# A change to a kernel

A Trainium2 kernel in Tile for eight cores. Each change is traced through the code before it is run; then its result is given, and at the end why.

## The inputs

From the reference program:

~~~python
kernel_name = 'mk_seq_postln_d1_jaxref_r8_6c5482'
~~~

The reference program's inputs, by name, type and shape, before any split over the cores:

~~~text
L0_attn_x: bfloat16 [32, 256, 128]
L0_attn_W_attn: bfloat16 [384, 128]
L0_attn_W_proj: bfloat16 [128, 128]
L0_attn_lora_attn_A: bfloat16 [128, 64]
L0_attn_lora_attn_B: bfloat16 [64, 384]
L0_attn_lora_proj_A: bfloat16 [128, 64]
L0_attn_lora_proj_B: bfloat16 [64, 128]
L0_attn_bn_gamma: bfloat16 [384]
L0_attn_bn_beta: bfloat16 [384]
L0_ffn_router_ln_scale: bfloat16 [128]
L0_ffn_router_ln_bias: bfloat16 [128]
L0_ffn_router_w: bfloat16 [8, 128]
L0_ffn_router_b: bfloat16 [8]
L0_ffn_expert_ln_scale: bfloat16 [8, 128]
L0_ffn_expert_ln_bias: bfloat16 [8, 128]
L0_ffn_w1: bfloat16 [8, 512, 128]
L0_ffn_b1: bfloat16 [8, 512]
L0_ffn_w2: bfloat16 [8, 128, 512]
L0_ffn_b2: bfloat16 [8, 128]
~~~

## The kernel

This version passes the check below.

~~~python
import contextlib
import concourse.bass as bass
import concourse.tile as tile
from concourse import mybir
from concourse.libnrt import PhysicalAddress, get_dma_mask_from_physical, logical_to_physical_core_id
F32 = mybir.dt.float32
BF = mybir.dt.bfloat16
ACT = mybir.ActivationFunctionType
OP = mybir.AluOpType
AX = mybir.AxisListType
ENG = mybir.EngineType
GROUP = [list(range(8))]
AXES = ("core_a", "core_b", "hbm")
SH = 0.25
def input_shard_spec():
    return {
        "L0_attn_x": (AXES, None, None),
        "L0_ffn_w1": (AXES, None, None),
        "L0_ffn_w2": (AXES, None, None),
        "L0_ffn_b1": (AXES, None),
        "L0_ffn_expert_ln_scale": (AXES, None),
        "L0_ffn_expert_ln_bias": (AXES, None),
    }
def kernel(tc, ins, outs):
    nc = tc.nc
    out = outs[0]
    V, S, P, T, D = nc.vector, nc.scalar, nc.gpsimd, nc.tensor, nc.sync
    with (
        tc.sbuf_pool(name="const", bufs=1) as cp,
        tc.sbuf_pool(name="work", bufs=3) as wp,
        tc.psum_pool(name="pf", bufs=4, reuse_waits="tile") as pf,
        tc.psum_pool(name="ph", bufs=2, reuse_waits="tile") as ph,
    ):
        def p1(shape, dt=F32):
            return pf.tile(shape, dt, name="p1")
        def p2(shape, dt=F32):
            return ph.tile(shape, dt, name="p2")
        rows = cp.tile([40, 128], BF, name="rows")
        V.memset(rows[:], 0.0)
        la = cp.tile([128, 64], BF, name="la")
        D.dma_start(out=la[:], in_=ins["L0_attn_lora_attn_A"][:, :])
        xt = cp.tile([128, 8, 128], BF, name="xt")
        D.dma_start(out=xt[:].rearrange("p (b q) c -> p b (q c)", q=2),
                    in_=ins["L0_attn_x"][:, :, :].rearrange("b (p q) c -> p b (q c)", q=2))
        wa = cp.tile([128, 3, 128], BF, name="wa")
        D.dma_start(out=wa[:].rearrange("p g c -> p (g c)"),
                    in_=ins["L0_attn_W_attn"][:, :].rearrange("(p g) c -> p (g c)", g=3))
        lb = cp.tile([64, 3, 128], BF, name="lb")
        D.dma_start(out=lb[:], in_=ins["L0_attn_lora_attn_B"][:, :].rearrange("r (m c) -> r m c", m=3))
        D.dma_start(out=rows[0:3, :], in_=ins["L0_attn_bn_gamma"][:].rearrange("(g d) -> g d", d=128))
        D.dma_start(out=rows[3:6, :], in_=ins["L0_attn_bn_beta"][:].rearrange("(g d) -> g d", d=128))
        D.dma_start(out=rows[32:33, :], in_=ins["L0_ffn_expert_ln_scale"][:, :])
        D.dma_start(out=rows[33:34, :], in_=ins["L0_ffn_expert_ln_bias"][:, :])
        w1n = cp.tile([128, 4, 128], BF, name="w1n")
        D.dma_start(out=w1n[:].rearrange("h k c -> h (k c)"),
                    in_=ins["L0_ffn_w1"][0, :, :].rearrange("(h k) c -> h (k c)", k=4))
        lpa = cp.tile([128, 64], BF, name="lpa")
        D.dma_start(out=lpa[:], in_=ins["L0_attn_lora_proj_A"][:, :])
        wpj = cp.tile([128, 128], BF, name="wpj")
        D.dma_start(out=wpj[:], in_=ins["L0_attn_W_proj"][:, :])
        lpb = cp.tile([64, 128], BF, name="lpb")
        D.dma_start(out=lpb[:], in_=ins["L0_attn_lora_proj_B"][:, :])
        b1r = cp.tile([1, 512], BF, name="b1r")
        D.dma_start(out=b1r[:], in_=ins["L0_ffn_b1"][:, :])
        w2n = cp.tile([128, 512], BF, name="w2n")
        D.dma_start(out=w2n[:], in_=ins["L0_ffn_w2"][0, :, :])
        frow = cp.tile([18, 128], BF, name="frow")
        D.dma_start(out=frow[0:1, :], in_=ins["L0_ffn_router_ln_scale"][:].rearrange("(g d) -> g d", d=128))
        D.dma_start(out=frow[1:2, :], in_=ins["L0_ffn_router_ln_bias"][:].rearrange("(g d) -> g d", d=128))
        D.dma_start(out=frow[2:10, :], in_=ins["L0_ffn_router_w"][:, :])
        D.dma_start(out=frow[10:18, :], in_=ins["L0_ffn_b2"][:, :])
        rb = cp.tile([1, 8], BF, name="rb")
        D.dma_start(out=rb[:], in_=ins["L0_ffn_router_b"][:].rearrange("(o e) -> o e", o=1))
        S.preload_act_table_set("natural_log_exp_and_others")
        wz = cp.tile([128, 512], BF, name="wz")
        V.memset(wz[:], 0.0)
        idb = cp.tile([128, 128], BF, name="idb")
        V.memset(idb[:], 0.0)
        P.affine_select(out=idb[:], in_=idb[:], compare_op=OP.not_equal, fill=1.0, base=0,
                        pattern=[[-1, 128]], channel_multiplier=1)
        idf = cp.tile([128, 128], F32, name="idf")
        V.memset(idf[:], 0.0)
        P.affine_select(out=idf[:], in_=idf[:], compare_op=OP.not_equal, fill=1.0, base=0,
                        pattern=[[-1, 128]], channel_multiplier=1)
        cen = cp.tile([128, 128], BF, name="cen")
        P.tensor_scalar(out=cen[:], in0=idf[:], scalar1=-1.0 / 128.0, scalar2=None, op0=OP.add)
        oneb = cp.tile([128, 1], BF, name="oneb")
        V.memset(oneb[:], 1.0)
        avg = cp.tile([128, 1], BF, name="avg")
        V.memset(avg[:], 1.0 / 128)
        one1 = cp.tile([1, 128], BF, name="one1")
        V.memset(one1[:], 1.0)
        sel1 = cp.tile([1, 128], BF, name="sel1")
        V.memset(sel1[:], 1.0 / (128 * SH))
        ex = cp.tile([128, 4], F32, name="ex")
        V.memset(ex[:], -0.5)
        eps5 = cp.tile([128, 1], F32, name="eps5")
        V.memset(eps5[:], 1e-5)
        msk = cp.tile([128, 2, 2, 128], BF, name="msk")
        V.memset(msk[:], 0.0)
        for q in range(2):
            for q2 in range(2):
                P.affine_select(out=msk[:, q, q2, :], in_=msk[:, q, q2, :], compare_op=OP.is_ge, fill=-1e30,
                                base=-1 if (q, q2) == (0, 1) else 0, pattern=[[-1, 128]], channel_multiplier=1)
        onef = cp.tile([128, 1], F32, name="onef")
        V.memset(onef[:], 1.0)
        def t_(shape, dt, name):
            return cp.tile(shape, dt, name=name)
        wmtb = t_([128, 3, 128], BF, "wmtb")
        at = t_([64, 128], BF, "at")
        gh = t_([128, 128], BF, "gh")
        gl = t_([128, 128], BF, "gl")
        sq = t_([128, 3, 128], F32, "sq")
        gsh = t_([128, 1], BF, "gsh")
        gsl = t_([128, 1], BF, "gsl")
        stt = t_([128, 6], F32, "stt")
        sta = t_([128, 8, 6], F32, "sta")
        xT = t_([128, 1024], BF, "xT")
        w1T = t_([128, 512], BF, "w1T")
        wpk = t_([128, 1024], BF, "wpk")
        wall = t_([128, 8, 1024], BF, "wall")
        colv = t_([128, 40], F32, "colv")
        dcol = t_([128, 1], F32, "dcol")
        dcs = t_([128, 1], F32, "dcs")
        dB = t_([128, 128], BF, "dB")
        gk = t_([128, 5], F32, "gk")
        kr = t_([128, 1024], BF, "kr")
        qr = t_([128, 1024], BF, "qr")
        qs = t_([128, 1024], BF, "qs")
        vr = t_([128, 1024], BF, "vr")
        rraw = t_([128, 128], BF, "rraw")
        bvb = t_([128, 1], BF, "bvb")
        brow = t_([1, 128], BF, "brow")
        acT = t_([64, 128], BF, "acT")
        wmc = t_([128, 128], BF, "wmc")
        rmb = t_([128, 128], BF, "rmb")
        xm = t_([128, 8, 1], F32, "xm")
        colf = t_([128, 18], F32, "colf")
        rwT = t_([128, 8], F32, "rwT")
        rwh = t_([128, 8], BF, "rwh")
        rwl = t_([128, 8], BF, "rwl")
        rc = t_([128, 1], F32, "rc")
        rcb = t_([128, 128], F32, "rcb")
        rbb = t_([128, 1, 8], F32, "rbb")
        b2t = t_([128, 8], BF, "b2t")
        b2c = t_([8, 128], BF, "b2c")
        mom = t_([128, 6], F32, "mom")
        m2 = t_([128, 3], F32, "m2")
        var = t_([128, 3], F32, "var")
        lnv = t_([128, 3], F32, "lnv")
        rsd = t_([128, 3], F32, "rsd")
        sc = t_([128, 1], F32, "sc")
        mg = t_([128, 2], F32, "mg")
        t1 = t_([128, 1], F32, "t1")
        tt = t_([128, 1], F32, "tt")
        av = t_([128, 1], F32, "av")
        vv_ = t_([128, 8, 128], BF, "vv_")
        xc = t_([128, 8, 128], F32, "xc")
        u = t_([128, 8, 128], F32, "u")
        ss = t_([128, 8], F32, "ss")
        xhb = t_([128, 1024], BF, "xhb")
        xhl = t_([128, 1024], BF, "xhl")
        acc = t_([128, 8, 128], F32, "acc")
        y = t_([128, 8, 128], BF, "y")
        sp, nm, pr, sm, ri, prT, va, r1, xh, rs0, gt, gTs, hts, o_ps, lgs, prT_ps, gb = ({} for _ in range(17))
        def spin(n, wu):
            for _ in range(n):
                T.matmul(wu, lhsT=wz[:, :128], rhs=wz[:], start=True, stop=True)
        def scale_q(b, eng):
            bs = slice(b * 256, (b + 1) * 256)
            eng.tensor_scalar(out=qs[:, bs], in0=qr[:, bs], scalar1=sc[:], scalar2=tt[:], op0=OP.mult, op1=OP.add)
        def scores(b, qq=(0, 1)):
            t0 = b * 256
            for q in qq:
                T.matmul(sp[b, q], lhsT=idb[:], rhs=msk[:, q, :, :].rearrange("p a b -> p (a b)"),
                         start=True, stop=False)
                T.matmul(sp[b, q], lhsT=qs[:, t0 + q * 128:t0 + (q + 1) * 128], rhs=kr[:, t0:t0 + 256],
                         start=False, stop=True)
        def peak(b, q=None, s_p=None):
            if b not in nm:
                nm[b] = t_([128, 2], F32, f"nm{b}")
            if q is None:
                V.tensor_reduce(out=nm[b][:], in_=s_p, axis=AX.X, op=OP.max, negate=True)
            else:
                V.tensor_reduce(out=nm[b][:, q:q + 1], in_=sp[b, q], axis=AX.X, op=OP.max, negate=True)
        def exps(b, qq=(0, 1)):
            if b not in pr:
                pr[b] = t_([128, 2, 256], BF, f"pr{b}")
                sm[b] = t_([128, 2], F32, f"sm{b}")
            for q in qq:
                S.activation(pr[b][:, q, :], sp[b, q], ACT.Exp, bias=nm[b][:, q:q + 1],
                             accum_out=sm[b][:, q:q + 1])
        def values(lo, hi, copy):
            n = 2 * (hi - lo)
            v_p = p1([128, n, 128])
            T.matmul(v_p[:], lhsT=one1[:], rhs=brow[:].rearrange("o (n d) -> o n d", n=1).to_broadcast([1, n, 128]),
                     start=True, stop=False)
            for j in range(2 * lo, 2 * hi):
                T.matmul(v_p[:, j - 2 * lo, :], lhsT=vr[:, j * 128:(j + 1) * 128], rhs=rmb[:], start=False,
                         stop=(j == 2 * hi - 1))
            return lambda: copy(vv_[:, 2 * lo:2 * hi, :], v_p[:])
        def turn(b):
            z = p1([128, 2, 256], BF)
            prT_ps[b] = z
            for q in range(2):
                turn_q(b, q, z[:, q, :])
        def turn_q(b, q, dst):
            for q2 in range(2):
                T.transpose(dst[:, q2 * 128:(q2 + 1) * 128], pr[b][:, q, q2 * 128:(q2 + 1) * 128], idb[:])
        def turned(b):
            prT[b] = t_([128, 2, 256], BF, f"prT{b}")
            V.tensor_copy(prT[b][:], prT_ps[b][:])
        def attend(b, o_=None):
            if o_ is not None:
                o_ps[b] = [o_[0][:], o_[1][:]]
            else:
                o_p = p1([128, 2, 128])
                o_ps[b] = [o_p[:, q, :] for q in range(2)]
            for q in range(2):
                for q2 in range(2):
                    T.matmul(o_ps[b][q], lhsT=prT[b][:, q, q2 * 128:(q2 + 1) * 128], rhs=vv_[:, 2 * b + q2, :],
                             start=(q2 == 0), stop=(q2 == 1))
        def residual(b):
            ri[b] = t_([128, 2], F32, f"ri{b}")
            V.reciprocal(ri[b][:], sm[b][:])
            for q in range(2):
                j = 2 * b + q
                V.scalar_tensor_tensor(out=u[:, j, :], in0=o_ps[b][q], scalar=ri[b][:, q:q + 1], in1=xc[:, j, :],
                                       op0=OP.mult, op1=OP.add)
        def squares(b, act=()):
            for q in range(2):
                j = 2 * b + q
                us = wp.tile([128, 128], F32, name="us")
                if q in act:
                    S.activation(us[:], u[:, j, :], ACT.Square, accum_out=ss[:, j:j + 1])
                else:
                    V.tensor_tensor_reduce(out=us[:], in0=u[:, j, :], in1=u[:, j, :], scale=1.0, scalar=0.0,
                                           op0=OP.mult, op1=OP.add, accum_out=ss[:, j:j + 1])
        def norms(b):
            jj = slice(2 * b, 2 * b + 2)
            va[b] = t_([128, 2, 2], F32, f"va{b}")
            V.tensor_scalar(out=va[b][:, 0, :], in0=ss[:, jj], scalar1=(1.0 + 1e-6) / 128, scalar2=1e-11,
                            op0=OP.mult, op1=OP.add)
            r1[b] = t_([128, 2], F32, f"r1{b}")
            P.tensor_tensor(out=r1[b][:], in0=va[b][:, 0, :], in1=ex[:, 0:2], op=OP.pow)
            V.tensor_scalar(out=va[b][:, 1, :], in0=ss[:, jj], scalar1=1.0 / 128, scalar2=1e-5, op0=OP.mult, op1=OP.add)
        def norm_x(b, eng):
            xh[b] = t_([128, 2, 128], F32, f"xh{b}")
            for q in range(2):
                eng.tensor_scalar(out=xh[b][:, q, :], in0=u[:, 2 * b + q, :], scalar1=r1[b][:, q:q + 1], scalar2=SH,
                                  op0=OP.mult, op1=OP.add)
        def base(b):
            rs0[b] = t_([128, 2], F32, f"r0{b}")
            P.tensor_tensor(out=rs0[b][:], in0=va[b][:, 1, :], in1=ex[:, 0:2], op=OP.pow)
            for q in range(2):
                P.tensor_scalar(out=acc[:, 2 * b + q, :], in0=u[:, 2 * b + q, :], scalar1=rs0[b][:, q:q + 1], scalar2=None,
                                op0=OP.mult)
        def flip(b, xh_p=None):
            if xh_p is None:
                xh_p = p1([128, 512])
            for q in range(2):
                T.transpose(xh_p[:, q * 128:(q + 1) * 128], xh[b][:, q, :], idf[:])
            hs = slice(b * 256, (b + 1) * 256)
            V.tensor_copy(xhb[:, hs], xh_p[:, 0:256])
            V.tensor_tensor(out=xhl[:, hs], in0=xh_p[:, 0:256], in1=xhb[:, hs], op=OP.subtract)
        def route_pe(b):
            lg_p = lgs[b] = p1([128, 2, 8])
            for q in range(2):
                js = slice((2 * b + q) * 128, (2 * b + q + 1) * 128)
                T.matmul(lg_p[:, q, :], lhsT=xhb[:, js], rhs=rwh[:], start=True, stop=False)
                T.matmul(lg_p[:, q, :], lhsT=xhb[:, js], rhs=rwl[:], start=False, stop=False)
                T.matmul(lg_p[:, q, :], lhsT=xhl[:, js], rhs=rwh[:], start=False, stop=True)
        def route(b):
            lg = t_([128, 2, 8], F32, f"lg{b}")
            V.tensor_tensor(out=lg[:], in0=lgs[b][:], in1=rbb[:].to_broadcast([128, 2, 8]), op=OP.add)
            mx = t_([128, 2, 8], F32, f"mx{b}")
            for q in range(2):
                V.max(mx[:, q, :], lg[:, q, :])
            dd = t_([128, 2, 1], F32, f"dd{b}")
            V.tensor_tensor(out=dd[:], in0=mx[:, :, 0:1], in1=mx[:, :, 1:2], op=OP.subtract)
            th = t_([128, 2, 1], F32, f"th{b}")
            S.activation(th[:], dd[:], ACT.Tanh, scale=0.5)
            is1 = t_([128, 2, 8], F32, f"is1{b}")
            V.tensor_tensor(out=is1[:], in0=lg[:], in1=mx[:, :, 0:1].to_broadcast([128, 2, 8]), op=OP.is_ge)
            is2 = t_([128, 2, 8], F32, f"is2{b}")
            V.tensor_tensor(out=is2[:], in0=lg[:], in1=mx[:, :, 1:2].to_broadcast([128, 2, 8]), op=OP.is_ge)
            def rest():
                g2 = t_([128, 2, 1], F32, f"g2{b}")
                V.tensor_scalar(out=g2[:], in0=th[:], scalar1=-0.5, scalar2=0.5, op0=OP.mult, op1=OP.add)
                g_ = gt[b] = t_([128, 2, 8], F32, f"gt{b}")
                V.tensor_tensor(out=g_[:], in0=is1[:], in1=th[:].to_broadcast([128, 2, 8]), op=OP.mult)
                V.tensor_tensor(out=g_[:], in0=g_[:], in1=g2[:].to_broadcast([128, 2, 8]), op=OP.add)
                V.tensor_tensor(out=g_[:], in0=g_[:], in1=is2[:], op=OP.mult)
                gb[b] = t_([128, 2, 8], BF, f"gb{b}")
                V.tensor_copy(gb[b][:], g_[:])
            return rest
        def gates_t(b):
            gT_p = p1([8, 256], BF)
            for q in range(2):
                T.transpose(gT_p[:, q * 128:(q + 1) * 128], gb[b][:, q, :], idb[:])
            gTs[b] = t_([8, 256], BF, f"gT{b}")
            V.tensor_copy(gTs[b][:], gT_p[:])
        def biases(b):
            bb_p = p1([128, 2, 128])
            for q in range(2):
                T.matmul(bb_p[:, q, :], lhsT=gTs[b][:, q * 128:(q + 1) * 128], rhs=b2c[:], start=True, stop=True)
            a_ = acc[:, 2 * b:2 * b + 2, :]
            V.tensor_tensor(out=a_, in0=a_, in1=bb_p[:], op=OP.add)
        def up(b, e):
            h_p = p2([128, 4, 256])
            for k in range(4):
                T.matmul(h_p[:, k, :], lhsT=wall[:, e, k * 128:(k + 1) * 128], rhs=xhb[:, b * 256:(b + 1) * 256],
                         start=True, stop=True)
            ht = hts[b, e] = wp.tile([128, 4, 256], BF, name="ht")
            S.activation(ht[:], h_p[:], ACT.Gelu)
        def down(b, e):
            ht = hts.pop((b, e))
            if (b, e) == (3, 7):
                y_p = [p1([128, 128])[:] for _ in range(2)]
            else:
                y_ = p1([128, 2, 128])
                y_p = [y_[:, q, :] for q in range(2)]
            for q in range(2):
                for k in range(4):
                    T.matmul(y_p[q], lhsT=ht[:, k, q * 128:(q + 1) * 128],
                             rhs=wall[:, e, 512 + k * 128:512 + (k + 1) * 128], start=(k == 0), stop=(k == 3))
            for q in range(2):
                j = 2 * b + q
                V.scalar_tensor_tensor(out=acc[:, j, :], in0=y_p[q], scalar=gt[b][:, q, e:e + 1],
                                       in1=acc[:, j, :], op0=OP.mult, op1=OP.add)
        def finish(b):
            s2 = t_([128, 2], F32, f"s2{b}")
            r2 = t_([128, 2], F32, f"r2{b}")
            for q in range(2):
                asq = wp.tile([128, 128], F32, name="asq")
                a_ = acc[:, 2 * b + q, :]
                if b == 3 and q == 0:
                    S.activation(asq[:], a_, ACT.Square, accum_out=s2[:, q:q + 1])
                else:
                    V.tensor_tensor_reduce(out=asq[:], in0=a_, in1=a_, scale=1.0, scalar=0.0,
                                           op0=OP.mult, op1=OP.add, accum_out=s2[:, q:q + 1])
            if b == 3:
                S.activation(r2[:], s2[:], ACT.Ln, scale=1.0 / 128, bias=eps5[:])
                S.activation(r2[:], r2[:], ACT.Exp, scale=-0.5)
                V.tensor_scalar(out=y[:, 6, :], in0=acc[:, 6, :], scalar1=r2[:, 0:1], scalar2=None, op0=OP.mult)
                S.mul(y[:, 7, :], acc[:, 7, :], r2[:, 1:2])
                return
            V.tensor_scalar(out=s2[:], in0=s2[:], scalar1=1.0 / 128, scalar2=1e-5, op0=OP.mult, op1=OP.add)
            P.tensor_tensor(out=r2[:], in0=s2[:], in1=ex[:, 0:2], op=OP.pow)
            for q in range(2):
                P.tensor_scalar(out=y[:, 2 * b + q, :], in0=acc[:, 2 * b + q, :], scalar1=r2[:, q:q + 1], scalar2=None,
                                op0=OP.mult)
        od = out[:, :, :].rearrange("(r b) (p q) c -> p r b (q c)", r=8, q=2)
        def ship(lo, hi, late=lambda: None):
            allo = t_([128, hi - lo, 8, 256], BF, f"allo{lo}")
            with tc.collective(replica_groups=GROUP, shared_outs=[allo[:]], sems=hi - lo,
                               alternate_barrier_sems=True) as cc:
                cc.wait_entry_barrier(synchronizes=[allo[:]])
                late()
                for arm in tc.SwitchCoreId([ENG.Pool, ENG.SP], n=256):
                    r = arm.logical % 8
                    phys = [logical_to_physical_core_id(arm.logical - r + k, arm.node_id_4, trn_type="TRN2")
                            for k in range(8)]
                    mask = [get_dma_mask_from_physical(ph, phys[0]) for ph in phys]
                    pa = PhysicalAddress.from_phys(phys[0], node_id=arm.node_id_4)
                    if r > 0:
                        for b in range(lo, hi):
                            cc.remote_dma(allo[:, b - lo, r, :], y[:, 2 * b:2 * b + 2, :].rearrange("p j c -> p (j c)"),
                                          remote_sem=cc.sems[b - lo], pid=pa.pnc, routing_id=pa.rid,
                                          dma_engine_mask=mask[r])
                    else:
                        D.dma_start(out=od[:, 0, lo:hi],
                                    in_=y[:, 2 * lo:2 * hi, :].rearrange("p (b q) c -> p b (q c)", q=2))
                        for b in range(lo, hi):
                            cc.wait_inc(cc.sems[b - lo], sum(m.bit_count() for m in mask[1:]),
                                        acquire=[allo[:, b - lo, 1:8, :]])
                            D.dma_start(out=od[:, 1:8, b], in_=allo[:, b - lo, 1:8, :])
        with tc.manual_schedule(engines={ENG.PE, ENG.Activation, ENG.DVE, ENG.Pool}):
            spin(5, p2([128, 512])[:])
            at_p = p1([64, 128], BF)
            T.transpose(at_p[:], la[:], idb[:])
            S.copy(at[:], at_p[:])
            g_p = p1([128, 128])
            for j in range(8):
                T.matmul(g_p[:], lhsT=xt[:, j, :], rhs=xt[:, j, :], start=(j == 0), stop=(j == 7))
            wmt_p = p1([128, 384])
            for g in range(3):
                T.matmul(wmt_p[:, bass.ds(g, 128, step=3)], lhsT=wa[:, g, :], rhs=idb[:], start=(g == 0), stop=False)
            for m in range(3):
                T.matmul(wmt_p[:, bass.ds(m, 128, step=3)], lhsT=lb[:, m, :], rhs=at[:], start=False, stop=(m == 2))
            V.tensor_copy(gh[:], g_p[:])
            V.tensor_tensor(out=gl[:], in0=g_p[:], in1=gh[:], op=OP.subtract)
            for g in range(3):
                S.copy(wmtb[:, g, :], wmt_p[:, g * 128:(g + 1) * 128])
            gs_p = p1([128, 1])
            for j in range(8):
                T.matmul(gs_p[:], lhsT=xt[:, j, :], rhs=oneb[:], start=(j == 0), stop=(j == 7))
            V.tensor_copy(gsh[:], gs_p[:])
            V.tensor_tensor(out=gsl[:], in0=gs_p[:], in1=gsh[:], op=OP.subtract)
            xT_p = [p2([128, 512], BF) for _ in range(2)]
            def turn_x(hf):
                for j in range(4):
                    T.transpose(xT_p[hf][:, j * 128:(j + 1) * 128], xt[:, 4 * hf + j, :], idb[:])
                S.copy(xT[:, hf * 512:(hf + 1) * 512], xT_p[hf][:])
            turn_x(0)
            tg_p = [p1([128, 128]) for _ in range(3)]
            for g in range(3):
                T.matmul(tg_p[g][:], lhsT=gh[:], rhs=wmtb[:, g, :], start=True, stop=False)
                T.matmul(tg_p[g][:], lhsT=gl[:], rhs=wmtb[:, g, :], start=False, stop=True)
            stt_p = p1([128, 6])
            for g in range(3):
                T.matmul(stt_p[:, g:g + 1], lhsT=wmtb[:, g, :], rhs=gsh[:], start=True, stop=False)
                T.matmul(stt_p[:, g:g + 1], lhsT=wmtb[:, g, :], rhs=gsl[:], start=False, stop=True)
            for g in range(3):
                V.tensor_tensor(out=sq[:, g, :], in0=tg_p[g][:], in1=wmtb[:, g, :], op=OP.mult)
                T.matmul(stt_p[:, 3 + g:4 + g], lhsT=sq[:, g, :], rhs=onef[:], start=True, stop=True)
            turn_x(1)
            V.tensor_scalar(out=stt[:], in0=stt_p[:], scalar1=1.0 / 8192.0, scalar2=None, op0=OP.mult)
            link = contextlib.ExitStack()
            cc = link.enter_context(tc.collective(replica_groups=GROUP, shared_outs=[sta[:], wall[:]], sems=2))
            n0 = cc.remote_dma_broadcast_einops(sta[:], stt[:], remote_sem=cc.sems[0], repeat="R p f -> S p R f")
            cc.wait_inc(cc.sems[0], n0, acquire=[sta[:]])
            rt_p = p1([128, 40], BF)
            T.transpose(rt_p[:], rows[:], idb[:40, :40])
            V.tensor_copy(colv[:], rt_p[:])
            wt_p = p1([128, 512], BF)
            for k in range(4):
                T.transpose(wt_p[:, k * 128:(k + 1) * 128], w1n[:, k, :], idb[:])
            V.tensor_copy(w1T[:], wt_p[:])
            V.scalar_tensor_tensor(out=dcol[:], in0=colv[:, 32:33], scalar=-SH, in1=colv[:, 33:34], op0=OP.mult, op1=OP.add)
            kr_p = p2([128, 1024])
            for hf in range(2):
                hs = slice(hf * 512, (hf + 1) * 512)
                T.matmul(kr_p[:, hs], lhsT=wmtb[:, 1, :], rhs=xT[:, hs], start=True, stop=True)
            for hf in range(2):
                hs = slice(hf * 512, (hf + 1) * 512)
                S.copy(kr[:, hs], kr_p[:, hs])
            xm_p = p1([128, 8])
            for j in range(8):
                T.matmul(xm_p[:, j:j + 1], lhsT=xT[:, j * 128:(j + 1) * 128], rhs=avg[:], start=True, stop=True)
            V.tensor_scalar(out=dcs[:], in0=dcol[:], scalar1=1.0 / (128 * SH), scalar2=None, op0=OP.mult)
            V.tensor_copy(xm[:, :, 0], xm_p[:])
            V.scalar_tensor_tensor(out=dB[:], in0=idb[:], scalar=colv[:, 32:33], in1=dcs[:].to_broadcast([128, 128]),
                                   op0=OP.mult, op1=OP.add)
            qr_p = p2([128, 1024])
            for hf in range(2):
                hs = slice(hf * 512, (hf + 1) * 512)
                T.matmul(qr_p[:, hs], lhsT=wmtb[:, 0, :], rhs=xT[:, hs], start=True, stop=True)
            V.tensor_copy(qr[:, 0:512], qr_p[:, 0:512])
            ac_p = p1([64, 128])
            T.matmul(ac_p[:], lhsT=lpa[:], rhs=cen[:], start=True, stop=True)
            w2_p = p1([128, 4, 128])
            for k in range(4):
                T.matmul(w2_p[:, k, :], lhsT=w2n[:, bass.ds(k, 128, step=4)], rhs=cen[:], start=True, stop=True)
            S.copy(acT[:], ac_p[:])
            S.copy(wpk[:, 512:], w2_p[:].rearrange("h k d -> h (k d)"))
            P.tensor_scalar(out=gk[:, 0:1], in0=colv[:, 1:2], scalar1=128.0 ** -0.5, scalar2=None, op0=OP.mult)
            P.tensor_scalar(out=gk[:, 4:5], in0=colv[:, 2:3], scalar1=-1.0, scalar2=None, op0=OP.mult)
            P.tensor_tensor(out=gk[:, 1:2], in0=colv[:, 0:1], in1=gk[:, 0:1], op=OP.mult)
            P.tensor_tensor(out=gk[:, 2:3], in0=colv[:, 3:4], in1=gk[:, 0:1], op=OP.mult)
            P.tensor_scalar(out=gk[:, 3:4], in0=gk[:, 1:2], scalar1=-1.0, scalar2=None, op0=OP.mult)
            def center(b):
                P.tensor_tensor(out=xc[:, 2 * b:2 * b + 2, :], in0=xt[:, 2 * b:2 * b + 2, :],
                                in1=xm[:, 2 * b:2 * b + 2, :].to_broadcast([128, 2, 128]), op=OP.subtract)
            center(0)
            center(1)
            V.tensor_reduce(out=mom[:], in_=sta[:].rearrange("p r s -> p s r"), axis=AX.X, op=OP.add)
            V.tensor_tensor(out=m2[:], in0=mom[:, 0:3], in1=mom[:, 0:3], op=OP.mult)
            V.tensor_tensor(out=var[:], in0=mom[:, 3:6], in1=m2[:], op=OP.subtract)
            V.tensor_scalar(out=var[:], in0=var[:], scalar1=0.0, scalar2=1e-5, op0=OP.max, op1=OP.add)
            S.activation(lnv[:], var[:], ACT.Ln)
            S.activation(rsd[:], lnv[:], ACT.Exp, scale=-0.5)
            V.tensor_tensor(out=mg[:, 0:1], in0=mom[:, 0:1], in1=gk[:, 3:4], op=OP.mult)
            V.tensor_tensor(out=mg[:, 1:2], in0=mom[:, 2:3], in1=gk[:, 4:5], op=OP.mult)
            V.tensor_copy(qr[:, 512:], qr_p[:, 512:])
            d_p = p1([128, 512])
            T.matmul(d_p[:], lhsT=dB[:], rhs=w1T[:], start=True, stop=False)
            T.matmul(d_p[:], lhsT=sel1[:], rhs=b1r[:].rearrange("e (h k) -> e k h", k=4), start=False, stop=True)
            S.copy(wpk[:, 0:512], d_p[:])
            n1 = cc.remote_dma_broadcast_einops(wall[:], wpk[:], remote_sem=cc.sems[1], repeat="R p f -> S p R f")
            wmc_p = p1([128, 128])
            T.matmul(wmc_p[:], lhsT=wpj[:], rhs=cen[:], start=True, stop=False)
            T.matmul(wmc_p[:], lhsT=lpb[:], rhs=acT[:], start=False, stop=True)
            vr_p = p2([128, 1024])
            for hf in range(2):
                hs = slice(hf * 512, (hf + 1) * 512)
                T.matmul(vr_p[:, hs], lhsT=wmtb[:, 2, :], rhs=xT[:, hs], start=True, stop=True)
            fr_p = p1([128, 18], BF)
            T.transpose(fr_p[:], frow[:], idb[:18, :18])
            S.copy(wmc[:], wmc_p[:])
            for hf in range(2):
                hs = slice(hf * 512, (hf + 1) * 512)
                S.copy(vr[:, hs], vr_p[:, hs])
            V.scalar_tensor_tensor(out=t1[:], in0=rsd[:, 0:1], scalar=mg[:, 0:1], in1=gk[:, 2:3], op0=OP.mult, op1=OP.add)
            V.scalar_tensor_tensor(out=sc[:], in0=rsd[:, 0:1], scalar=rsd[:, 1:2], in1=gk[:, 1:2], op0=OP.mult, op1=OP.mult)
            V.tensor_tensor(out=tt[:], in0=t1[:], in1=rsd[:, 1:2], op=OP.mult)
            V.tensor_tensor(out=av[:], in0=rsd[:, 2:3], in1=colv[:, 2:3], op=OP.mult)
            V.scalar_tensor_tensor(out=bvb[:], in0=rsd[:, 2:3], scalar=mg[:, 1:2], in1=colv[:, 5:6], op0=OP.mult, op1=OP.add)
            scale_q(0, V)
            V.tensor_copy(colf[:], fr_p[:])
            scale_q(2, P)
            r_p = p1([128, 128])
            T.matmul(r_p[:], lhsT=wpj[:], rhs=wmc[:], start=True, stop=True)
            s0 = [p1([128, 512]) for _ in range(2)]
            s1 = p2([128, 2, 512])
            s2_ = p2([128, 2, 512])
            for q in range(2):
                sp[0, q] = s0[q][:, 0:256]
                sp[1, q] = s1[:, 0, q * 256:(q + 1) * 256]
                sp[2, q] = s2_[:, 0, q * 256:(q + 1) * 256]
            scale_q(1, V)
            V.tensor_copy(rraw[:], r_p[:])
            S.mul(rmb[:], r_p[:], av[:])
            scores(0)
            br_p = p1([1, 128])
            T.matmul(br_p[:], lhsT=bvb[:], rhs=rraw[:], start=True, stop=True)
            S.copy(brow[:], br_p[:])
            scores(1)
            scale_q(3, P)
            peak(0, 0)
            peak(0, 1)
            exps(0)
            values(0, 1, S.copy)()
            peak(1, s_p=s1[:, 0, :].rearrange("p (q t) -> p q t", q=2))
            exps(1)
            scores(2, (0,))
            prT[0] = t_([128, 2, 256], BF, "prT0")
            pt = [p1([128, 256], BF) for _ in range(2)]
            turn_q(0, 0, pt[0])
            scores(2, (1,))
            turn_q(0, 1, pt[1])
            for q in range(2):
                V.tensor_copy(prT[0][:, q, :], pt[q][:])
            P.tensor_scalar(out=rwT[:], in0=colf[:, 2:10], scalar1=colf[:, 0:1], scalar2=None, op0=OP.mult)
            P.tensor_copy(rwh[:], rwT[:])
            P.tensor_tensor(out=rwl[:], in0=rwT[:], in1=rwh[:], op=OP.subtract)
            P.tensor_scalar(out=rc[:], in0=colf[:, 0:1], scalar1=-SH, scalar2=colf[:, 1:2], op0=OP.mult, op1=OP.add)
            P.tensor_copy(rcb[:], rc[:].to_broadcast([128, 128]))
            P.tensor_copy(b2t[:], colf[:, 10:18])
            o0 = [p1([128, 128]) for _ in range(2)]
            v1 = values(1, 2, S.copy)
            attend(0, o0)
            peak(2, 0)
            exps(2, (0,))
            residual(0)
            squares(0, act=(1,))
            peak(2, 1)
            norms(0)
            exps(2, (1,))
            v1()
            turn(1)
            s3 = p1([128, 2, 256])
            for q in range(2):
                sp[3, q] = s3[:, q, :]
            scores(3)
            peak(3, s_p=s3[:])
            exps(3)
            S.preload_act_table_set("gelu_and_others")
            xh_p0 = p1([128, 512])
            spin(2, xh_p0[:])
            v23 = values(2, 4, V.tensor_copy)
            norm_x(0, V)
            flip(0, xh_p0)
            turned(1)
            rb_p = p1([128, 512])
            T.matmul(rb_p[:, 0:8], lhsT=rcb[:], rhs=colf[:, 2:10], start=True, stop=False)
            T.matmul(rb_p[:, 0:8], lhsT=one1[:], rhs=rb[:], start=False, stop=True)
            T.matmul(rb_p[0:8, 8:136], lhsT=b2t[:], rhs=cen[:], start=True, stop=True)
            V.tensor_copy(rbb[:, 0, :], rb_p[:, 0:8])
            V.tensor_copy(b2c[:], rb_p[0:8, 8:136])
            cc.wait_inc(cc.sems[1], n1, acquire=[wall[:]])
            link.close()
            base(0)
            center(2)
            center(3)
            seq = [(b, e) for b in range(4) for e in range(8)]
            for i in range(34):
                if i < 32:
                    up(*seq[i])
                b, e = divmod(i, 8)
                if b < 3:
                    n = b + 1
                    if e == 0:
                        if b == 0:
                            route_pe(0)
                        attend(n)
                        if b == 0:
                            rest = route(0)
                    if e == 1:
                        if b == 0:
                            rest()
                        residual(n)
                        squares(n)
                        norms(n)
                        norm_x(n, P)
                        base(n)
                    if e == 2 and b == 0:
                        v23()
                        turn(2)
                        turned(2)
                    if e == 5 and b == 0:
                        turn(3)
                        turned(3)
                    if e == 4:
                        flip(n)
                    if e == 6:
                        route_pe(n)
                        gates_t(b)
                        rest = route(n)
                    if e == 7:
                        biases(b)
                        rest()
                if b == 3 and e == 1:
                    gates_t(b)
                if b == 3 and e == 3:
                    biases(b)
                if i >= 2:
                    down(*seq[i - 2])
                    if seq[i - 2][1] == 7 and i < 33:
                        finish(seq[i - 2][0])
                if i == 26:
                    ship(0, 3)
                if i == 31:
                    S.preload_act_table_set("natural_log_exp_and_others")
            ship(3, 4, lambda: finish(3))
~~~

## The check

Each version is built for the chip and then run in the instruction-level simulator with its race detector on. The run must end, and the outputs must be finite and agree with the reference within bounds. A version can fail by a data race, a semaphore race, a deadlock, NaN or inf, wrong values, a read of memory that it has not written, or a refusal by the build. The simulator fills memory that was never written with NaN and refuses most reads of bytes that still belong to an earlier tile. Tile gives a tile its slot at its first write; tiles of one tag take their slots in the order in which the code first writes them, while other ready work may be reordered; a deadlock over slots is found when the kernel is built.

## Change 1, to the kernel above

~~~diff
--- before.py
+++ after.py
@@ -40,28 +40,29 @@
         la = cp.tile([128, 64], BF, name="la")
         D.dma_start(out=la[:], in_=ins["L0_attn_lora_attn_A"][:, :])
         xt = cp.tile([128, 8, 128], BF, name="xt")
-        D.dma_start(out=xt[:].rearrange("p (b q) c -> p b (q c)", q=2),
+        S.dma_start(out=xt[:].rearrange("p (b q) c -> p b (q c)", q=2),
                     in_=ins["L0_attn_x"][:, :, :].rearrange("b (p q) c -> p b (q c)", q=2))
+        S.preload_act_table_set("natural_log_exp_and_others")
         wa = cp.tile([128, 3, 128], BF, name="wa")
         D.dma_start(out=wa[:].rearrange("p g c -> p (g c)"),
                     in_=ins["L0_attn_W_attn"][:, :].rearrange("(p g) c -> p (g c)", g=3))
         lb = cp.tile([64, 3, 128], BF, name="lb")
         D.dma_start(out=lb[:], in_=ins["L0_attn_lora_attn_B"][:, :].rearrange("r (m c) -> r m c", m=3))
-        D.dma_start(out=rows[0:3, :], in_=ins["L0_attn_bn_gamma"][:].rearrange("(g d) -> g d", d=128))
-        D.dma_start(out=rows[3:6, :], in_=ins["L0_attn_bn_beta"][:].rearrange("(g d) -> g d", d=128))
-        D.dma_start(out=rows[32:33, :], in_=ins["L0_ffn_expert_ln_scale"][:, :])
-        D.dma_start(out=rows[33:34, :], in_=ins["L0_ffn_expert_ln_bias"][:, :])
+        S.dma_start(out=rows[0:3, :], in_=ins["L0_attn_bn_gamma"][:].rearrange("(g d) -> g d", d=128))
+        S.dma_start(out=rows[3:6, :], in_=ins["L0_attn_bn_beta"][:].rearrange("(g d) -> g d", d=128))
+        S.dma_start(out=rows[32:33, :], in_=ins["L0_ffn_expert_ln_scale"][:, :])
+        S.dma_start(out=rows[33:34, :], in_=ins["L0_ffn_expert_ln_bias"][:, :])
         w1n = cp.tile([128, 4, 128], BF, name="w1n")
         D.dma_start(out=w1n[:].rearrange("h k c -> h (k c)"),
                     in_=ins["L0_ffn_w1"][0, :, :].rearrange("(h k) c -> h (k c)", k=4))
+        b1r = cp.tile([1, 512], BF, name="b1r")
+        D.dma_start(out=b1r[:], in_=ins["L0_ffn_b1"][:, :])
         lpa = cp.tile([128, 64], BF, name="lpa")
         D.dma_start(out=lpa[:], in_=ins["L0_attn_lora_proj_A"][:, :])
         wpj = cp.tile([128, 128], BF, name="wpj")
         D.dma_start(out=wpj[:], in_=ins["L0_attn_W_proj"][:, :])
         lpb = cp.tile([64, 128], BF, name="lpb")
         D.dma_start(out=lpb[:], in_=ins["L0_attn_lora_proj_B"][:, :])
-        b1r = cp.tile([1, 512], BF, name="b1r")
-        D.dma_start(out=b1r[:], in_=ins["L0_ffn_b1"][:, :])
         w2n = cp.tile([128, 512], BF, name="w2n")
         D.dma_start(out=w2n[:], in_=ins["L0_ffn_w2"][0, :, :])
         frow = cp.tile([18, 128], BF, name="frow")
@@ -71,7 +72,6 @@
         D.dma_start(out=frow[10:18, :], in_=ins["L0_ffn_b2"][:, :])
         rb = cp.tile([1, 8], BF, name="rb")
         D.dma_start(out=rb[:], in_=ins["L0_ffn_router_b"][:].rearrange("(o e) -> o e", o=1))
-        S.preload_act_table_set("natural_log_exp_and_others")
         wz = cp.tile([128, 512], BF, name="wz")
         V.memset(wz[:], 0.0)
         idb = cp.tile([128, 128], BF, name="idb")
@@ -117,8 +117,10 @@
         sta = t_([128, 8, 6], F32, "sta")
         xT = t_([128, 1024], BF, "xT")
         w1T = t_([128, 512], BF, "w1T")
-        wpk = t_([128, 1024], BF, "wpk")
-        wall = t_([128, 8, 1024], BF, "wall")
+        wpu = t_([128, 512], BF, "wpu")
+        wpd = t_([128, 512], BF, "wpd")
+        wup = t_([128, 8, 512], BF, "wup")
+        wdn = t_([128, 8, 512], BF, "wdn")
         colv = t_([128, 40], F32, "colv")
         dcol = t_([128, 1], F32, "dcol")
         dcs = t_([128, 1], F32, "dcs")
@@ -309,7 +311,7 @@
         def up(b, e):
             h_p = p2([128, 4, 256])
             for k in range(4):
-                T.matmul(h_p[:, k, :], lhsT=wall[:, e, k * 128:(k + 1) * 128], rhs=xhb[:, b * 256:(b + 1) * 256],
+                T.matmul(h_p[:, k, :], lhsT=wup[:, e, k * 128:(k + 1) * 128], rhs=xhb[:, b * 256:(b + 1) * 256],
                          start=True, stop=True)
             ht = hts[b, e] = wp.tile([128, 4, 256], BF, name="ht")
             S.activation(ht[:], h_p[:], ACT.Gelu)
@@ -323,7 +325,7 @@
             for q in range(2):
                 for k in range(4):
                     T.matmul(y_p[q], lhsT=ht[:, k, q * 128:(q + 1) * 128],
-                             rhs=wall[:, e, 512 + k * 128:512 + (k + 1) * 128], start=(k == 0), stop=(k == 3))
+                             rhs=wdn[:, e, k * 128:(k + 1) * 128], start=(k == 0), stop=(k == 3))
             for q in range(2):
                 j = 2 * b + q
                 V.scalar_tensor_tensor(out=acc[:, j, :], in0=y_p[q], scalar=gt[b][:, q, e:e + 1],
@@ -417,7 +419,7 @@
             turn_x(1)
             V.tensor_scalar(out=stt[:], in0=stt_p[:], scalar1=1.0 / 8192.0, scalar2=None, op0=OP.mult)
             link = contextlib.ExitStack()
-            cc = link.enter_context(tc.collective(replica_groups=GROUP, shared_outs=[sta[:], wall[:]], sems=2))
+            cc = link.enter_context(tc.collective(replica_groups=GROUP, shared_outs=[sta[:], wup[:], wdn[:]], sems=3))
             n0 = cc.remote_dma_broadcast_einops(sta[:], stt[:], remote_sem=cc.sems[0], repeat="R p f -> S p R f")
             cc.wait_inc(cc.sems[0], n0, acquire=[sta[:]])
             rt_p = p1([128, 40], BF)
@@ -453,7 +455,8 @@
             for k in range(4):
                 T.matmul(w2_p[:, k, :], lhsT=w2n[:, bass.ds(k, 128, step=4)], rhs=cen[:], start=True, stop=True)
             S.copy(acT[:], ac_p[:])
-            S.copy(wpk[:, 512:], w2_p[:].rearrange("h k d -> h (k d)"))
+            S.copy(wpd[:], w2_p[:].rearrange("h k d -> h (k d)"))
+            n1 = cc.remote_dma_broadcast_einops(wdn[:], wpd[:], remote_sem=cc.sems[1], repeat="R p f -> S p R f")
             P.tensor_scalar(out=gk[:, 0:1], in0=colv[:, 1:2], scalar1=128.0 ** -0.5, scalar2=None, op0=OP.mult)
             P.tensor_scalar(out=gk[:, 4:5], in0=colv[:, 2:3], scalar1=-1.0, scalar2=None, op0=OP.mult)
             P.tensor_tensor(out=gk[:, 1:2], in0=colv[:, 0:1], in1=gk[:, 0:1], op=OP.mult)
@@ -468,16 +471,14 @@
             V.tensor_tensor(out=m2[:], in0=mom[:, 0:3], in1=mom[:, 0:3], op=OP.mult)
             V.tensor_tensor(out=var[:], in0=mom[:, 3:6], in1=m2[:], op=OP.subtract)
             V.tensor_scalar(out=var[:], in0=var[:], scalar1=0.0, scalar2=1e-5, op0=OP.max, op1=OP.add)
+            S.copy(qr[:, 512:], qr_p[:, 512:])
             S.activation(lnv[:], var[:], ACT.Ln)
             S.activation(rsd[:], lnv[:], ACT.Exp, scale=-0.5)
             V.tensor_tensor(out=mg[:, 0:1], in0=mom[:, 0:1], in1=gk[:, 3:4], op=OP.mult)
             V.tensor_tensor(out=mg[:, 1:2], in0=mom[:, 2:3], in1=gk[:, 4:5], op=OP.mult)
-            V.tensor_copy(qr[:, 512:], qr_p[:, 512:])
             d_p = p1([128, 512])
             T.matmul(d_p[:], lhsT=dB[:], rhs=w1T[:], start=True, stop=False)
             T.matmul(d_p[:], lhsT=sel1[:], rhs=b1r[:].rearrange("e (h k) -> e k h", k=4), start=False, stop=True)
-            S.copy(wpk[:, 0:512], d_p[:])
-            n1 = cc.remote_dma_broadcast_einops(wall[:], wpk[:], remote_sem=cc.sems[1], repeat="R p f -> S p R f")
             wmc_p = p1([128, 128])
             T.matmul(wmc_p[:], lhsT=wpj[:], rhs=cen[:], start=True, stop=False)
             T.matmul(wmc_p[:], lhsT=lpb[:], rhs=acT[:], start=False, stop=True)
@@ -488,16 +489,15 @@
             fr_p = p1([128, 18], BF)
             T.transpose(fr_p[:], frow[:], idb[:18, :18])
             S.copy(wmc[:], wmc_p[:])
-            for hf in range(2):
-                hs = slice(hf * 512, (hf + 1) * 512)
-                S.copy(vr[:, hs], vr_p[:, hs])
+            S.copy(wpu[:], d_p[:])
+            n2 = cc.remote_dma_broadcast_einops(wup[:], wpu[:], remote_sem=cc.sems[2], repeat="R p f -> S p R f")
+            S.copy(vr[:, 0:512], vr_p[:, 0:512])
             V.scalar_tensor_tensor(out=t1[:], in0=rsd[:, 0:1], scalar=mg[:, 0:1], in1=gk[:, 2:3], op0=OP.mult, op1=OP.add)
             V.scalar_tensor_tensor(out=sc[:], in0=rsd[:, 0:1], scalar=rsd[:, 1:2], in1=gk[:, 1:2], op0=OP.mult, op1=OP.mult)
             V.tensor_tensor(out=tt[:], in0=t1[:], in1=rsd[:, 1:2], op=OP.mult)
-            V.tensor_tensor(out=av[:], in0=rsd[:, 2:3], in1=colv[:, 2:3], op=OP.mult)
-            V.scalar_tensor_tensor(out=bvb[:], in0=rsd[:, 2:3], scalar=mg[:, 1:2], in1=colv[:, 5:6], op0=OP.mult, op1=OP.add)
             scale_q(0, V)
-            V.tensor_copy(colf[:], fr_p[:])
+            P.tensor_tensor(out=av[:], in0=rsd[:, 2:3], in1=colv[:, 2:3], op=OP.mult)
+            P.tensor_scalar(out=bvb[:], in0=rsd[:, 2:3], scalar1=mg[:, 1:2], scalar2=colv[:, 5:6], op0=OP.mult, op1=OP.add)
             scale_q(2, P)
             r_p = p1([128, 128])
             T.matmul(r_p[:], lhsT=wpj[:], rhs=wmc[:], start=True, stop=True)
@@ -510,7 +510,6 @@
                 sp[2, q] = s2_[:, 0, q * 256:(q + 1) * 256]
             scale_q(1, V)
             V.tensor_copy(rraw[:], r_p[:])
-            S.mul(rmb[:], r_p[:], av[:])
             scores(0)
             br_p = p1([1, 128])
             T.matmul(br_p[:], lhsT=bvb[:], rhs=rraw[:], start=True, stop=True)
@@ -519,18 +518,22 @@
             scale_q(3, P)
             peak(0, 0)
             peak(0, 1)
+            V.tensor_scalar(out=rmb[:], in0=r_p[:], scalar1=av[:], scalar2=None, op0=OP.mult)
             exps(0)
             values(0, 1, S.copy)()
-            peak(1, s_p=s1[:, 0, :].rearrange("p (q t) -> p q t", q=2))
-            exps(1)
-            scores(2, (0,))
+            peak(1, 0)
+            S.copy(vr[:, 512:], vr_p[:, 512:])
+            exps(1, (0,))
             prT[0] = t_([128, 2, 256], BF, "prT0")
             pt = [p1([128, 256], BF) for _ in range(2)]
             turn_q(0, 0, pt[0])
-            scores(2, (1,))
+            scores(2)
             turn_q(0, 1, pt[1])
-            for q in range(2):
-                V.tensor_copy(prT[0][:, q, :], pt[q][:])
+            V.tensor_copy(prT[0][:, 0, :], pt[0][:])
+            V.tensor_copy(colf[:], fr_p[:])
+            V.tensor_copy(prT[0][:, 1, :], pt[1][:])
+            peak(1, 1)
+            exps(1, (1,))
             P.tensor_scalar(out=rwT[:], in0=colf[:, 2:10], scalar1=colf[:, 0:1], scalar2=None, op0=OP.mult)
             P.tensor_copy(rwh[:], rwT[:])
             P.tensor_tensor(out=rwl[:], in0=rwT[:], in1=rwh[:], op=OP.subtract)
@@ -538,37 +541,31 @@
             P.tensor_copy(rcb[:], rc[:].to_broadcast([128, 128]))
             P.tensor_copy(b2t[:], colf[:, 10:18])
             o0 = [p1([128, 128]) for _ in range(2)]
-            v1 = values(1, 2, S.copy)
             attend(0, o0)
-            peak(2, 0)
-            exps(2, (0,))
+            v1 = values(1, 2, V.tensor_copy)
             residual(0)
             squares(0, act=(1,))
+            peak(2, 0)
+            norms(0)
             peak(2, 1)
-            norms(0)
-            exps(2, (1,))
-            v1()
+            exps(2)
             turn(1)
             s3 = p1([128, 2, 256])
             for q in range(2):
                 sp[3, q] = s3[:, q, :]
             scores(3)
-            peak(3, s_p=s3[:])
+            peak(3, 0)
+            norm_x(0, V)
+            peak(3, 1)
             exps(3)
             S.preload_act_table_set("gelu_and_others")
             xh_p0 = p1([128, 512])
-            spin(2, xh_p0[:])
-            v23 = values(2, 4, V.tensor_copy)
-            norm_x(0, V)
+            spin(1, xh_p0[:])
             flip(0, xh_p0)
+            v1()
             turned(1)
-            rb_p = p1([128, 512])
-            T.matmul(rb_p[:, 0:8], lhsT=rcb[:], rhs=colf[:, 2:10], start=True, stop=False)
-            T.matmul(rb_p[:, 0:8], lhsT=one1[:], rhs=rb[:], start=False, stop=True)
-            T.matmul(rb_p[0:8, 8:136], lhsT=b2t[:], rhs=cen[:], start=True, stop=True)
-            V.tensor_copy(rbb[:, 0, :], rb_p[:, 0:8])
-            V.tensor_copy(b2c[:], rb_p[0:8, 8:136])
-            cc.wait_inc(cc.sems[1], n1, acquire=[wall[:]])
+            cc.wait_inc(cc.sems[1], n1, acquire=[wdn[:]])
+            cc.wait_inc(cc.sems[2], n2, acquire=[wup[:]])
             link.close()
             base(0)
             center(2)
@@ -578,30 +575,49 @@
                 if i < 32:
                     up(*seq[i])
                 b, e = divmod(i, 8)
+                if i >= 2:
+                    down(*seq[i - 2])
+                    if seq[i - 2][1] == 7 and i < 33:
+                        finish(seq[i - 2][0])
+                if i == 0:
+                    rb_p = p1([128, 512])
+                    T.matmul(rb_p[:, 0:8], lhsT=rcb[:], rhs=colf[:, 2:10], start=True, stop=False)
+                    T.matmul(rb_p[:, 0:8], lhsT=one1[:], rhs=rb[:], start=False, stop=True)
+                    T.matmul(rb_p[0:8, 8:136], lhsT=b2t[:], rhs=cen[:], start=True, stop=True)
+                    V.tensor_copy(rbb[:, 0, :], rb_p[:, 0:8])
+                    V.tensor_copy(b2c[:], rb_p[0:8, 8:136])
+                    route_pe(0)
+                    rest = route(0)
+                if i == 1:
+                    rest()
+                    attend(1)
+                    residual(1)
+                    squares(1)
+                    norms(1)
+                    norm_x(1, P)
+                    base(1)
+                if i == 2:
+                    v23 = values(2, 4, V.tensor_copy)
+                if i == 3:
+                    v23()
+                    turn(2)
+                if i == 4:
+                    turned(2)
+                    flip(1)
+                if i == 5:
+                    turn(3)
+                    turned(3)
                 if b < 3:
                     n = b + 1
-                    if e == 0:
-                        if b == 0:
-                            route_pe(0)
+                    if e == 0 and b:
                         attend(n)
-                        if b == 0:
-                            rest = route(0)
-                    if e == 1:
-                        if b == 0:
-                            rest()
+                    if e == 1 and b:
                         residual(n)
                         squares(n)
                         norms(n)
                         norm_x(n, P)
                         base(n)
-                    if e == 2 and b == 0:
-                        v23()
-                        turn(2)
-                        turned(2)
-                    if e == 5 and b == 0:
-                        turn(3)
-                        turned(3)
-                    if e == 4:
+                    if e == 4 and b:
                         flip(n)
                     if e == 6:
                         route_pe(n)
@@ -614,10 +630,6 @@
                     gates_t(b)
                 if b == 3 and e == 3:
                     biases(b)
-                if i >= 2:
-                    down(*seq[i - 2])
-                    if seq[i - 2][1] == 7 and i < 33:
-                        finish(seq[i - 2][0])
                 if i == 26:
                     ship(0, 3)
                 if i == 31:
~~~

### Trace

1. The diff, in order.
- Loads of `xt` and four `rows` slices move from `D` to `S`; the `S` table preload and the `b1r` load move up.
- `wpk`/`wall` become `wpu`, `wpd` [128,512] and `wup`, `wdn` [128,8,512].
- `up` reads `wup`; `down` reads `wdn[:, e, k*128:...]`.
- The collective takes `sems=3`. `n1` sends `wpd` on sem 1 earlier; `n2` sends `wpu` on sem 2.
- `qr[:,512:]` moves to `S`; `vr` is copied as two split halves; `av` and `bvb` move to Pool; `rmb` moves to DVE, later; the `colf` copy is far later.
- Peaks and exps of blocks 1 to 3 are reordered; `v1` uses a DVE copy, later; `spin` drops to 1; `rb_p` and `v23` move into the loop.
- In the loop `down`/`finish` move before the routing work, and steps of blocks 0 to 3 are pinned to i=0..5.

2. Loads. `V.memset(rows[:], 0.0)` precedes the four `S.dma_start` writes, and Tile tracks that write-after-write. ACT may issue plain DMAs. `b1r` is still written before the `sel1` matmul.

3. New weight buffers. Is every byte written under its new name? `S.copy(wpd[:], w2_p...)` fills 512 columns and `S.copy(wpu[:], d_p[:])` fills 512. The broadcasts fill all eight ranks of `wdn` and `wup`. `down` for k=3 reads 384:512, in range. Bytes per partition are 1024+1024 against 2048, and 8192+8192 against 16384: no growth.

4. Semaphores. Sem 0 gets `n0`, sem 1 `n1`, sem 2 `n2`, each one sender per core and one wait. `cc.wait_inc(cc.sems[1], n1, acquire=[wdn[:]])` and the sem 2 line both come before `link.close()` and before `up(0,0)`. No two broadcasts in flight share a count. `wpu` and `wpd` are never rewritten, so a source cannot change during a send. The collective's own entry barrier is not printed; both new outputs are named in `shared_outs`.

5. p2 slots (two of two banks). First-write order: spin, xT 0, xT 1, `kr_p`, `qr_p`, `vr_p`, `s1`, `s2_`, then `h_p`. `s1` needs `qr_p` gone: a DVE copy of its first half, an ACT copy of its second. Different banks, neither dependent on scores. `s2_` needs `vr_p` gone, now by `S.copy(vr[:, 512:], vr_p[:, 512:])`. Ahead of that on ACT are `exps(0)` and the `values(0, 1, S.copy)` copy, needing PE work placed before `scores(2)`. No cycle. `up(0,0)` and `up(0,1)` need `exps(1,(1,))` and `exps(2)`, both earlier.

6. p1 slots (four of one bank). `fr_p` now lives until `V.tensor_copy(colf[:], fr_p[:])`, and `r_p` until `rmb`. At `br_p` the live tiles are `fr_p`, `r_p`, `s0[0]`, `s0[1]`: all four. Can `br_p` ever get a bank? PE stands at `br_p` with `scores(0)` issued. DVE's order is `scale_q(1, V)`, `rraw`, `peak(0, 0)`, `peak(0, 1)`, `rmb`; the peaks need only `scores(0)`. `rmb` needs `av`, made on Pool from `rsd` and `colv`, ahead of `scale_q(2, P)` there. None needs `br_p`. So `rmb` releases `r_p` and `br_p` can take it.

7. That release is written after `br_p` in the code, and `fr_p`, the oldest tile, is released only after `turn_q(0, 0, pt[0])`, which PE issues after `br_p`. Strict rotation by age would make this a cycle. Slots come from a free pool, and deadlock is judged across engines, so `r_p`'s bank serves. How `reuse_waits="tile"` treats this is not printed, which leaves some risk.

8. p1 onwards. `v_p` for block 0 can take `br_p`'s bank after `S.copy(brow)`. `exps(0)` frees both `s0` banks for `pt`. DVE then copies `pt[0]`, copies `colf`, and copies `pt[1]`; `turn_q(0, 1)` waits for `scores(2)`, shown free in step 5. `o0` takes two and `v1` a third. `turn(1)` takes the fourth. `residual(0)` frees the `o0` pair for `s3` and `xh_p0`: live are `v1`, z, `s3`, `xh_p0`, exactly four. DVE does `flip(0, xh_p0)`, `v1()`, `turned(1)` with no new p1 tile required. Then `rb_p` and `lg_p` enter. Closed.

9. Data for attention. `values(0, 1)` reads `vr` 0:256 and `v1` reads 256:512, both from the early half-copy. Columns 512: are first read by `v23` at i=2, after the late copy. `rmb` is written before `values(0, 1)`. `bvb` as `tensor_scalar` gives rsd*mg+colv, the old formula, from SBUF operands only. `rwT` follows `colf` in code.

10. PSUM banks. `sp[1,0]` and `sp[1,1]` share a bank of `s1`. Could `exps(1, (0,))` on ACT meet `peak(1, 1)` on DVE? Reads against reads also collide, but Tile serializes any two engines on one bank of a tensor. The same covers `s2_` and `s3`. Could the `start=True` of q=1 hurt q=0? The Trainium skill's PSUM page has it clear bits and not data, and q=0 is already complete.

11. ACT and tables. Ln and Exp run under the preloaded set; the last Exp is `exps(3)`, before the gelu preload. `squares(0, act=(1,))` sits after `exps(1, (1,))`; `norms(0)` waits for it without a loop.

12. Loop trips. i=0: `up(0,0)`, `rb_p`, `route_pe(0)`, `route(0)`. `rbb` and `rwh` exist. i=1: `rest()` writes `gt[0]`; `attend(1)` has `prT[1]` and `v1`. i=2: `down(0,0)` reads `gt[0]`, `base(0)`'s `acc`, and `wdn`. `v23` is held past one `y_`, copied at i=3, then `turn(2)`; i=4 `turned(2)`, `flip(1)`. i=5 turns block 3. i=6 routes block 1 after its `xhb`.

13. Later trips. i=8: `down(0,6)`, then `attend(2)` with `prT[2]` and `vv_` ready. i=9: `down(0,7)`, `finish(0)`; `biases(0)` was at i=7. i=10: `down(1,0)` uses `gt[1]` from i=7. i=25 finishes block 2 before `ship(0, 3)` at i=26. i=33: `down(3,7)`, while `finish(3)` stays in `ship`. `ht` has three slots: `up` i reuses i-3's, read by `down` at trip i-1.

14. Weighing: no operand, count, unwritten read or sum fails. The riskiest new access is `br_p` with all four banks occupied, closed by `V.tensor_scalar(out=rmb[:], in0=r_p[:], ...)`, which can proceed independently. A build deadlock there is the principal alternative; the forecast is a pass.

Verdict before the run: it passes the check (chance of passing: 68 in 100).

### Result

The version passed the check.

## Why change 1 passed

A near version read memory that it had not written, or went out of bounds:

~~~text
concourse.bass_interp.WorkerFailure: Worker process crashed during simulation: 1 (exit code 1), 2 (exit code 1), 3 (exit code 1), 4 (exit code 1), 5 (exit code 1), 6 (exit code 1), 7 (exit code 1), 8 (exit code 1)
Worker 1 raised RuntimeError: Attempt to read data for sbuf tensor nm1_440 (id: 95) accessed memory that's uninitialized
(The other workers' errors are in this exception's `raised`, and on stderr.)
~~~

From that version to this one (the hunks that bear on the fault; 8 others are left out):

~~~diff
--- before.py
+++ after.py
@@ -527,5 +524,5 @@
             peak(1, 0)
             S.copy(vr[:, 512:], vr_p[:, 512:])
-            exps(1)
+            exps(1, (0,))
             prT[0] = t_([128, 2, 256], BF, "prT0")
             pt = [p1([128, 256], BF) for _ in range(2)]
@@ -537,4 +534,5 @@
             V.tensor_copy(prT[0][:, 1, :], pt[1][:])
             peak(1, 1)
+            exps(1, (1,))
             P.tensor_scalar(out=rwT[:], in0=colf[:, 2:10], scalar1=colf[:, 0:1], scalar2=None, op0=OP.mult)
             P.tensor_copy(rwh[:], rwT[:])
~~~

The place where the near version broke is block 1's softmax bias. `nm[1]` is a [128, 2] tile, and `peak(1, 0)` writes only column 0. `peak(1, 1)` writes column 1 much later, after both `prT[0]` copies. `exps(1, (0,))` reads `nm[b][:, 0:1]`, which is written by then. `exps(1, (1,))` stands after `peak(1, 1)`, so column 1 is written before ScalarE takes it as a bias.

The near version called `exps(1)` at the first place. Its default `qq=(0, 1)` also read `nm[b][:, 1:2]`, while `peak(1, 1)` still came later in the code. The message names exactly that tile, "sbuf tensor nm1_440 ... uninitialized". Tile orders a read behind earlier writes in code order; a write coded later cannot feed it.

The deciding rule is the check's refusal to read unwritten memory, applied to the code's order. Before the change, a single `peak(1, s_p=...)` wrote both columns ahead of `exps(1)`. In this version blocks 2 and 3 have both peaks ahead of `exps(2)` and `exps(3)`.

The run also shows the four-bank moment at `br_p` resolves: `rmb` is the last reader of `r_p` and needs nothing from `br_p`.

On a chip. No chip run of this version is shown, and a pass in the simulator leaves that open.

The trace in hindsight. Steps 6 and 8 decided the forecast, by following the `p1` banks through `br_p`, `pt` and `xh_p0`. The near version's hazard was not tested: step 10 set `exps(1, (0,))` beside `peak(1, 1)` only for bank collisions, and no step asked which column of `nm[1]` was written before each exp.

Step 11 is false in "the last Exp is `exps(3)`": `finish(3)` runs Ln and Exp later, under the set preloaded at `i == 31`.

The result settles step 7's doubt: the build found no deadlock over slots although `fr_p` outlives `br_p`'s first write. Step 4 left the collective's entry barrier unseen.

To carry over. When one reduction over a tile is split into per-column calls and moved apart, check for each reader which columns are written ahead of it in code order, default arguments such as `qq=(0, 1)` included.
